# A change to a kernel

A Trainium2 kernel in raw Bass. Each change is traced through the code before it is run; then its result is given, and at the end why.

## The inputs

From the reference program:

~~~python
kernel_name = 'mk_gnn_preln_d2_gnn_r8_d529f2'
~~~

The reference program's inputs, by name, type and shape:

~~~text
x: float32 [6250, 512]
src: int32 [100000]
dst: int32 [100000]
L0_gnn_W: float32 [8, 512, 64]
L0_gnn_att_w: float32 [8, 128]
L1_gnn_norm1_g: float32 [512]
L1_gnn_norm1_b: float32 [512]
L1_gnn_norm2_g: float32 [512]
L1_gnn_norm2_b: float32 [512]
L1_gnn_W_conv: float32 [512, 512]
L1_gnn_b_conv: float32 [512]
L1_gnn_Wq: float32 [512, 512]
L1_gnn_Wk: float32 [512, 512]
L1_gnn_Wv: float32 [512, 512]
L1_gnn_Wo: float32 [512, 512]
L1_gnn_proj: float32 [256, 64]
~~~

## The kernel

This version passes the check below. Parts that the changes do not touch are left out, as marked.

~~~python
from contextlib import ExitStack
import concourse.bass as bass
from concourse import mybir
P = 128
F32 = mybir.dt.float32
BF16 = mybir.dt.bfloat16
I32 = mybir.dt.int32
I16 = mybir.dt.int16
ALU = mybir.AluOpType
ACT = mybir.ActivationFunctionType
AX_X = mybir.AxisListType.X
N = 6250
E = 100000
D = 512
KD = D // P
H, O = 8, 64
TILES = (N + P - 1) // P
LAST = N - (TILES - 1) * P
HO = O + 1
ACC_W = H * HO
# ... lines 21 to 25 left out
COLS = 1024
# ... lines 27 to 40 left out
AD_W = 14 * D
assert EDGE_ROWS * EDGE_COLS == E and 2 * PAD_COLS >= LOT - 1 and 2 * TILES <= P and P * COLS == 1 << ALL_BITS
SB = COLS // P
LOTS = SB // 2
ROWS = -(-(E + TILES * (LOT - 1)) // COLS)
ROWS1 = -(-(E + TILES * (LOT1 - 1)) // COLS)
OFF = 128.0
BATCHES = ROWS // 2
# ... lines 49 to 53 left out
MAXN = 256
NT = MAXN // P
# ... lines 56 to 61 left out
        self.sem, self.names, self.n = sem, list(names), 0
# ... lines 63 to 68 left out
    def wait(self, engine, name):
        engine.wait_ge(self.sem, self.at[name])
def build(nc, x, src, dst, W0, att_w, norm1_g, norm1_b, norm2_g, norm2_b, W_conv, b_conv, Wq, Wk, Wv, Wo, proj, out):
    with ExitStack() as ctx:
# ... lines 73 to 76 left out
        def sem(name):
            return ctx.enter_context(nc.semaphore(name))
        v, s, g, pet = nc.vector, nc.scalar, nc.gpsimd, nc.tensor
# ... lines 80 to 85 left out
        acc = sb("acc", [P, TILES, ACC_W], F32)
        big = sb("big", [P, BIG_W], F32)
        minorA = sb("minorA", [P, SB, P], I16)
        minorB = sb("minorB", [P, SB, P], I16)
        nodeB = sb("nodeB", [P, SB, P], BF16)
        tables = sb("tables", [P, 2, LOTS, P], I32)
        tileA = tables[0:1, 0, :, :].rearrange("p a r -> p (a r)").rearrange("p (r a) -> p r a", a=LOTS)
        onehot = sb("onehot", [P, 2, SB, P], F32)
        onehotT0 = sb("onehotT0", [P, COLS], BF16)
        nodes_all = sb("nodes_all", [P, 2, COLS], BF16)
        tileB = tables[0:1, 1, :, :].rearrange("p a r -> p (a r)").bitcast(I16).rearrange("p (r b) -> p r b", b=SB)
        withinB = onehot[:, 1, :, :].rearrange("p b n -> p (b n)")
        tile_of_chunk = nodes_all[0:1, :, :].rearrange("p q c -> p (q c)").bitcast(I32).rearrange("p (r b) -> p r b", b=SB)
        def load_tiles(engine, table, row, first=0):
            _, tiles = nc.values_load_multi_w_load_instructions(
# ... lines 101 to 105 left out
        iota_row = sb("iota_row", [P, P], F32)
# ... lines 107 to 111 left out
        one_b = sb("one_b", [P, 1], BF16)
# ... lines 113 to 129 left out
        ident_b = ident_bf[:, :]
# ... lines 131 to 135 left out
        ad_flat = part_of(SB * D + SB // 2 * D, AD_W)
# ... lines 137 to 174 left out
        psA = pb("psA", [P, COLS], F32)
        psB = pb("psB", [P, COLS], F32)
        psCD = pb("psCD", [P, 3 * 512], F32)
        psC, psD = psCD[:, 0:COLS], psCD[:, COLS:3 * 512]
        psE = pb("psE", [P, 512], F32)
# ... lines 180 to 263 left out
        sortA = Sort("A", keysA, psA[:, :], wk1[:, 0:COLS // 2], sum(range(1, ROW_BITS + 1)))
# ... lines 265 to 269 left out
        DENSE_AT = {("A", 0): 14, ("A", 2): 5, ("A", 4): 5, ("A", 5): 1, ("A", 6): 4, ("A", 7): 1, ("A", 8): 4, ("A", 9): 2,
                    ("A", 10): 4, ("A", 11): 2, ("A", 12): 4}
        assert sum(DENSE_AT.values()) == TILES - 3
        block = ctx.enter_context(nc.Block())
        row_loaded = [sem("row_loaded0"), sem("row_loaded1")]
# ... lines 275 to 277 left out
        masks_in = [sem("masks_in0"), sem("masks_in1")]
# ... lines 279 to 292 left out
        weights_turned = sem("weights_turned")
        factors_ready = sem("factors_ready")
        scale_done = sem("scale_done")
        rescaled = sem("rescaled")
        weighted = sem("weighted")
        late_known = sem("late_known")
        late_weighted = sem("late_weighted")
        lot_ps = sem("lot_ps")
        onehot_b = onehot[:, :, :, :].rearrange("p q b n -> p (q b n)").bitcast(BF16)[:, 1::2].rearrange(
# ... lines 302 to 308 stand in the diff
        head_cols = acc_flat.rearrange("p (t h w) -> p t h w", t=TILES, w=HO)
        class Batch:
            def __init__(self, i, c):
                self.i, self.c, self.k = i, c, c % 2
            def ahead(self, n):
                return Batch(self.i, self.c + n)
            def __call__(self, per, plus):
                return self.c * per + plus if self.i is None else self.i * (2 * per) + (self.c * per + plus)
            def pair(self, per, plus):
# ... lines 318 to 320 left out
        def wait_count(engine, signal, value):
            if not isinstance(value, int) or value > 0:
                engine.wait_ge(signal, value)
        x_in = [sem(f"x_in{q}") for q in range(4)]
# ... lines 325 to 344 left out
        hout = ad_flat[:, 0:4 * D].rearrange("p (q d) -> p q d", q=4)
        hsq = rows[:, 4:8, :]
        hsum, hsqsum = rows[:, 0, :], rows[:, 1, :]
        hsum_ps, hsqsum_ps = psA[:, 0:D], psB[:, 0:D]
        sums_out = sem("sums_out")
        QUADS = TILES // 4
        assert TILES == 4 * QUADS + 1
        bnst = keyX[:, 0:6 * TILES].rearrange("p (t c) -> p t c", c=6)
        mean1, var1, dif1 = (keyX[:, 512 + 64 * n:512 + 64 * n + TILES] for n in range(3))
        def load_nodes(sp, r, q):
            sp.dma_start(nodes_all[:, q, :], slot_nodes[r, :].broadcast_to([P, COLS])).then_inc(row_loaded[q], 16)
        def load_masks(sp, b):
            sp.dma_start(breaks[:, b.k, 0:P], mask_table[bass.ds(b(P, 0), P), :]).then_inc(masks_in[b.k], 16)
            sp.dma_start(chunk_marks[0:H, b.k, :, :], chunk_table[:, bass.ds(b(CH, 0), CH)].unsqueeze(0)
                         .broadcast_to([H, 2, CH])).then_inc(masks_in[b.k], 16)
        def layer0_sync(sp):
# ... lines 361 to 366 left out
            def next_nodes(b, q):
                sp.wait_ge(onehotT_ready, b(2, q + 1))
                load_nodes(sp, bass.ds(b(2, q + 2), 1), q)
# ... lines 370 to 382 left out
            for q in range(2):
                sp.wait_ge(row_loaded[q], 16 * (BATCHES + 1))
            for k in range(2):
                sp.wait_ge(masks_in[k], 32 * ((BATCHES + 1 - k) // 2))
            sp.wait_ge(lot_added, ADD_CREDIT + ROWS * LOTS)
            for q in range(4):
                sp.dma_start(xin[:, q, :], x[q * P:(q + 1) * P, :]).then_inc(x_in[q], 16)
            sp.wait_ge(zeroed, 1)
            sp.dma_start(xlast[0:LAST, :], x[(TILES - 1) * P:N, :]).then_inc(x_last, 16)
            def store_x1(i, q):
                sp.wait_ge(x1_ready, i * 4 + (q + 1))
                sp.dma_start(x1_table[bass.ds(i * (4 * P) + q * P, P), :],
                             acc[:, bass.ds(i * 4 + q, 1), 0:D].rearrange("p a d -> p (a d)")).then_inc(x1_stored, 16)
            with sp.Fori(0, QUADS - 1) as i:
                for q in range(4):
                    store_x1(i, q)
                    sp.dma_start(xin[:, q, :], x[bass.ds(i * (4 * P) + (4 + q) * P, P), :]).then_inc(x_in[q], 16)
# ... lines 400 to 402 left out
            sp.dma_start(x1_table[(TILES - 1) * P:TILES * P, :], acc[:, TILES - 1, 0:D]).then_inc(x1_stored, 16)
            load_attention(sp)
            with sp.Fori(0, QUADS) as i:
                for q in range(4):
                    sp.wait_ge(h1_ready, i * 4 + (q + 1))
                    sp.dma_start(h1_table[bass.ds(i * (4 * P) + q * P, P), :], hout[:, q, :]).then_inc(h1_stored[q], 16)
# ... lines 409 to 411 left out
        def layer0_gpsimd(pool):
            def gather_batch(b, under_sort=False):
                for q in range(2):
# ... lines 415 to 417 left out
                    for a in range(LOTS):
                        pool.wait_ge(lot_ps, b(LB, q * LOTS + a + 1))
                        pool.sem_inc(hold, 1)
                        for u in (2 * a, 2 * a + 1):
                            g.indirect_dma_start(ring[:, b.k, q * SB + u, :], None, feat_table,
                                                 bass.IndirectOffsetOnAxis(ap=idx[:, 2 * b.k + q, u:u + 1], axis=0)).then_inc(rows_arrived[b.k], 16)
# ... lines 424 to 431 left out
            def scale_sums(t):
                row = head_cols[:, bass.ds(t, 1), :, 0:O].rearrange("p a h o -> p (a h) o")
                g.tensor_tensor(row, row, maxd[:, bass.ds(t, 1), :].rearrange("p a h -> p (a h)").unsqueeze(2)
                                .broadcast_to([P, H, O]), ALU.mult).then_inc(x_scaled, 1)
# ... lines 436 to 438 left out
        def layer0_scalar(act, link, links):
            def put_indices(minor_t, r, q, signal):
                s.copy(idx[:, q, :], minor_t[:, :, bass.ds(r, 1)].rearrange("p b a -> p (b a)")).then_inc(signal, 1)
# ... lines 442 to 446 left out
            def keep_onehot(b, q):
                act.wait_ge(turned_ps, b(2, q + 1))
                s.copy(onehot[:, q, :, :].rearrange("p b n -> p (b n)"), onehot_ps).then_inc(onehot_ready, 1)
# ... lines 450 to 464 left out
            def feed(b, this=None):
# ... lines 466 to 468 left out
                act.wait_ge(rows_arrived[b.k], b.pair(16 * CH, 16 * CH))
                act.sem_inc(hold, 1)
                wait_count(act, weights_turned, b(1, 0))
                s.copy(dst_logit.rearrange("p (c h) -> p c h", h=H), ring[:, b.k, :, ACC_W:ROW_W]).then_inc(dst_kept, 1)
                act.wait_ge(logit_done, b(1, 1))
                s.copy(logit, logit_ps).then_inc(logit_kept, 1)
# ... lines 475 to 509 left out
            def make_quads(first, last):
                with act.Fori(first, last) as i:
                    for q in range(4):
                        act.wait_ge(h_summed, i * 4 + (q - 3))
                        act.wait_ge(h1_stored[q], i * 16)
                        act.sem_inc(hold, 1)
# ... lines 516 to 518 left out
                        act.sem_inc(hold, 1)
# ... lines 520 to 537 left out
            act.wait_ge(h1_stored[0], 16 * QUADS)
            act.sem_inc(hold, 1)
# ... lines 540 to 544 left out
        def layer0_vector(dve, link, links):
            def make_onehotT(b, q):
                dve.wait_ge(row_loaded[q], b(16, 16))
                wait_count(dve, turned_ps, b(2, q - 1))
                v.tensor_scalar(onehotT[q], nodes_all[:, q, :], iota_col[:, 0:1], None,
                                ALU.is_equal).then_inc(onehotT_ready, 1)
# ... lines 551 to 556 left out
            def local_runs(b):
                dve.wait_ge(masks_in[b.k], b.pair(32, 32))
# ... lines 559 to 566 left out
            def carry_runs(b):
# ... lines 568 to 578 left out
                v.tensor_scalar(node_row[0:H, :], iota_row[0:H, :], first_node[:, bass.ds(b(1, 0), 1)], None,
                                ALU.is_equal).then_inc(carry_step, 1)
# ... lines 581 to 607 left out
            def weigh(b, a):
# ... lines 609 to 613 left out
                pair = ring[:, b.k, 2 * a:2 * a + 2, 0:ACC_W].rearrange("p b (h w) -> p b h w", w=HO)
# ... lines 615 to 625 left out
            def pass_batch(this, nxt):
                aft = nxt.ahead(1) if nxt else None
                if this:
                    tiles = load_tiles(dve, tileA, this(2, 0))
                for a in range(LB):
# ... lines 631 to 646 left out
                    if this:
                        add_lot(this, a, tiles[a % LOTS])
                        if a + 1 == LOTS:
                            tiles = load_tiles(dve, tileA, this(2, 1))
# ... lines 651 to 653 left out
            dve.sem_inc(lot_added, ADD_CREDIT)
# ... lines 655 to 662 left out
            dve.wait_ge(lot_added, ADD_CREDIT + ROWS * LOTS)
# ... lines 664 to 672 left out
            def row_moments(t):
                dve.wait_ge(x1_ready, t + 1)
                dve.sem_inc(hold, 1)
                v.bn_stats(bnst[:, bass.ds(t, 1), :].rearrange("p a c -> p (a c)"),
                           acc[:, bass.ds(t, 1), 0:D].rearrange("p a d -> p (a d)")).then_inc(normed, 1)
            for q in range(4):
                dve.wait_ge(x_in[q], 16)
# ... lines 680 to 682 left out
            with dve.Fori(1, QUADS) as i:
                for q in range(4):
                    dve.wait_ge(x_in[q], i * 16 + 16)
# ... lines 686 to 736 left out
        def layer0_tensor(pe, turn_fields):
# ... lines 738 to 774 left out
            def lot(b, a):
                q, psum = a // LOTS, (psA, psB)[a % 2]
# ... lines 777 to 789 left out
            def pass_batch(this, nxt):
                tiles = []
# ... lines 792 to 845 left out
        values = scratch(NT * H * (DH + 1)).rearrange("p (t h d) -> p t h d", t=NT, h=H)
        uk = scratch(H * NT * M).rearrange("p (h t m) -> p h t m", h=H, t=NT)
# ... lines 848 to 851 left out
        qf = oh_flat[:, 1024:2048].rearrange("p (q t m) -> p q t m", q=2, t=NT)
        attn = oh_flat[:, 0:NT * D].rearrange("p (t d) -> p t d", t=NT)
        look_f32 = look_flat.bitcast(F32)
        hA = look_f32[:, 0:NT * D].rearrange("p (t d) -> p t d", t=NT)
# ... lines 856 to 879 left out
        SDVE = Steps(sem("att_dve"), ["ones", "v0", "v1", "diag", "sel", "ones_mat"] + [f"mk{h}" for h in range(4)] +
# ... lines 881 to 890 left out
        shift_rows, bias_rows = (ad_flat[:, (4 + n) * D:(5 + n) * D] for n in range(2))
        shift_wide = rows2_flat[:, D:D + KD * P].rearrange("p (k m) -> p k m", k=KD)
        y_ps = psB[:, :].rearrange("p (q d) -> p q d", q=2)
# ... lines 894 to 899 left out
        rows_l1 = row_bufs((rows_flat, 4), (ad_flat[:, 6 * D:], 4), (rows2_flat, 2), (wk_flat, 2))
        RING1 = len(rows_l1) // LOTS
        CYCLE = 2 * RING1
        assert RING1 == 3
        class Row:
            def __init__(self, i, c):
                self.i, self.c, self.q, self.place = i, c, c % 2, c % RING1
            def __call__(self, per, plus):
                return self.c * per + plus if self.i is None else self.i * (CYCLE * per) + (self.c * per + plus)
            def turn(self, per, plus):
                n = self.c // RING1
# ... lines 911 to 918 stand in the diff
                do(Row(None, c))
            with engine.Fori(1 if first else 0, turns) as i:
                for c in range(CYCLE):
                    do(Row(i, c))
            for c in range(turns * CYCLE, ROWS1):
                do(Row(None, c))
        idx3 = sem("idx3")
        h_arrived = [[sem(f"h_arrived{q}{u}") for u in range(2)] for q in range(3)]
        onehot1_ready = sem("onehot1_ready")
        lot1_ps = sem("lot1_ps")
        lot1_added = sem("lot1_added")
# ... lines 930 to 935 left out
        rdeg = stat[:, 3, :]
        indc = stat[:, 1, :]
# ... lines 938 to 943 left out
        y_ready = sem("y_ready")
        y_kept = sem("y_kept")
        y_summed = sem("y_summed")
        g2_loaded = sem("g2_loaded")
        total_ps = sem("total_ps")
        diag2_ready = sem("diag2_ready")
        spread2_ps = sem("spread2_ps")
        bn2_step = sem("bn2_step")
        bn2_sd = sem("bn2_sd")
# ... lines 953 to 960 stand in the diff
        out_stored = [sem(f"out_stored{n}") for n in range(4)]
        scale_ps2, shift_ps2 = psB[:, 0:D], psB[:, D:2 * D]
        scale2, shift2, mean2, var2, sd2, g2c, b2c = (vecs[:, 28 + KD * n:28 + KD * (n + 1)] for n in range(7))
        spread2 = [ad_flat[:, (6 + n) * D:(7 + n) * D] for n in range(2)]
        obuf = rowsf[:, 4 * D:8 * D].rearrange("p (q d) -> p q d", q=4)
        tbuf = oh_flat[:, 0:4 * D].rearrange("p (q d) -> p q d", q=4)
        def w_by_block(w):
            return w.rearrange("(k p) d -> p k d", p=P)
        def row_of(vector):
            return vector.rearrange("(u c) -> u c", u=1)
        def wait_h1_stored(engine):
            for q in range(4):
                engine.wait_ge(h1_stored[q], 16 * (QUADS + (q == 0)))
        def load_attention(sp):
            for w, place in ((Wq, Wq_s), (Wk, Wk_s), (Wv, Wv_s)):
                sp.dma_start(place, w_by_block(w)).then_inc(Wqkv_loaded, 16)
            for u in range(2):
                sp.dma_start(proj_s[:, :, u, :], proj.rearrange("(t p) d -> p t d", p=P)).then_inc(proj_loaded, 16)
            for vector, place in ((norm1_g, g1c), (norm1_b, b1c)):
                sp.dma_start(place, vector.rearrange("(k p) -> p k", p=P), allow_slow_non_contiguous=True).then_inc(vec_loaded, 16)
        def layer1_sync(sp):
# ... lines 982 to 987 left out
            sp.dma_start(bias_rows, row_of(b_conv).broadcast_to([P, D])).then_inc(bc_loaded, 16)
            SPE.wait(sp, "wo")
            for vector, place in ((norm2_g, g2c), (norm2_b, b2c)):
                sp.dma_start(place, vector.rearrange("(k p) -> p k", p=P), allow_slow_non_contiguous=True).then_inc(g2_loaded, 16)
            sp.wait_ge(lot1_added, ADD1_CREDIT + ROWS1 * SB)
            for q in range(2):
                sp.dma_start(h_in[:, q, :], h1_table[q * P:(q + 1) * P, :]).then_inc(hc_in[q], 16)
            def load_x1(t):
                sp.dma_start(x1_places[t % AHEAD], x1_table[t * P:(t + 1) * P, :]).then_inc(x1_in[t % AHEAD], 16)
            for t in range(AHEAD):
                load_x1(t)
            with sp.Fori(0, DENSE_PAIRS - 1) as i:
                for q in range(2):
                    sp.wait_ge(y_ready, i * 2 + (q + 1))
                    sp.dma_start(h_in[:, q, :], h1_table[bass.ds(i * (2 * P) + (2 + q) * P, P), :]).then_inc(hc_in[q], 16)
# ... lines 1003 to 1007 left out
            for t in range(TILES):
# ... lines 1009 to 1011 left out
                if t + AHEAD < TILES:
                    load_x1(t + AHEAD)
            for q in range(4):
                sp.wait_ge(out_stored[q], 16 * (QUADS + (q == 0)))
        def layer1_gpsimd(pool):
            pool.wait_ge(h1_ready, SCRATCH // ACC_W)
            pool.wait_ge(hA_ready, NT)
# ... lines 1019 to 1023 left out
            pool.sem_inc(hold, 1)
            def gather_row(r):
                pool.wait_ge(idx3, r(1, 1))
                if r.i is None and r.c == RING1 - 1:
                    SPE.wait(pool, "aT")
                for hf in range(2):
                    pool.wait_ge(lot1_ps, r(SB, 4 * hf + 4))
                    pool.sem_inc(hold, 1)
                    for b in range(4 * hf, 4 * hf + 4):
                        g.indirect_dma_start(rows_l1[LOTS * r.place + b // 2][:, b % 2 * D:(b % 2 + 1) * D], None, h1_table,
                                             bass.IndirectOffsetOnAxis(ap=idx[:, r.place, b:b + 1], axis=0)).then_inc(h_arrived[r.place][hf], 16)
            for c in range(CYCLE):
                gather_row(Row(None, c))
            with pool.Fori(1, ROWS1 // CYCLE) as i:
                for c in range(CYCLE):
                    gather_row(Row(i, c))
            for c in range(ROWS1 // CYCLE * CYCLE, ROWS1):
                gather_row(Row(None, c))
            pool.wait_ge(lot1_added, ADD1_CREDIT + ROWS1 * SB)
# ... lines 1043 to 1045 left out
            def add_y(t, q, n=P):
                y = acc[0:n, bass.ds(t, 1), 0:D].rearrange("p a d -> p (a d)")
                g.tensor_tensor(ysum[0:n, :], ysum[0:n, :], y, ALU.add).then_inc(y_summed, 1)
                g.tensor_tensor(ysum2[0:n, :], ysum2[0:n, :], ysq[0:n, q, :], ALU.add).then_inc(y_summed, 1)
            with pool.Fori(0, DENSE_PAIRS) as i:
                for q in range(2):
                    pool.wait_ge(y_kept, i * 2 + (q + 1))
                    pool.sem_inc(hold, 1)
                    add_y(i * 2 + q, q)
                    pool.wait_ge(y_summed, i * 4 + (2 * q + 2))
                    pool.sem_inc(hold, 1)
            pool.wait_ge(y_kept, TILES)
            add_y(TILES - 1, 0, LAST)
            for t in range(TILES):
                q = t % 4
                pool.wait_ge(shifted, t + 1)
                pool.wait_ge(x1_in[t % AHEAD], x1_in_from[t % AHEAD] + 16 * (t // AHEAD + 1))
                if t >= 4:
                    pool.wait_ge(out_stored[q], 16 * (t // 4))
                g.tensor_tensor(obuf[:, q, :], tbuf[:, q, :], x1_places[t % AHEAD], ALU.add).then_inc(out_ready, 1)
        def layer1_scalar(act, link, links, put_indices):
            for c in range(RING1):
# ... lines 1068 to 1070 left out
            for h in hs:
# ... lines 1072 to 1075 left out
                done(s.copy(uk[:, h, :, :].rearrange("p t m -> p (t m)"), (psA, psB)[h // 2 % 2][:, h % 2 * 512:h % 2 * 512 + 512]), f"uk{h}")
            SDVE.wait(act, "bk")
            SACT.wait(act, f"uk{H - 1}")
            for h in hs:
                for t in range(NT):
                    ins = s.activation(uk[:, h, t, :], uk[:, h, t, :], ACT.Exp, bias=bias_k[:, 2 * h + t:2 * h + t + 1])
                done(ins, f"ek{h}")
            def exp_q(h):
                SDVE.wait(act, f"bq{h}")
                if h >= 2:
                    SPE.wait(act, f"qfT{h - 2}")
                for t in range(NT):
                    ins = s.activation(qf[:, h % 2, t, :], (psA, psB)[h // 2 % 2][:, h % 2 * 512 + t * M:h % 2 * 512 + (t + 1) * M],
# ... lines 1089 to 1092 left out
            for h in hs:
# ... lines 1094 to 1096 left out
                done(s.copy(qfT[:, h % 2, :, :].rearrange("p t n -> p (t n)"), psC[:, h % 2 * 512:h % 2 * 512 + 512]), f"qfT{h}")
                if h < H - 2:
                    exp_q(h + 2)
            SPE.wait(act, "aT")
            done(s.copy(attnT.rearrange("p k n -> p (k n)"), psA[:, :]), "aT")
            SPE.wait(act, "wo")
            done(s.copy(hattn.rearrange("p t d -> p (t d)"), psB[:, :]), "wo")
            def next_indices(r):
                for u in range(2):
# ... lines 1106 to 1112 stand in the diff
                    act.wait_ge(conv_ps, t - 1)
                s.copy(aggT[:, q, :], psC[:, q * 512:(q + 1) * 512]).then_inc(aggT_ready, 1)
            def keep_y(t, q, first=False):
                act.wait_ge(y_ready, t + 1)
                act.sem_inc(hold, 1)
                if not first:
                    act.wait_ge(y_summed, t * 2 - 2)
                s.activation(ysq[:, q, :], acc[:, bass.ds(t, 1), 0:D].rearrange("p a d -> p (a d)"),
                             ACT.Square).then_inc(y_kept, 1)
# ... lines 1122 to 1133 left out
        def layer1_vector(dve, link, links):
            done = SDVE.done
            dve.wait_ge(x1_stored, 16 * TILES)
            done(v.memset(values, 1.0), "ones")
            SDVE.wait(dve, "ones")
            for t, ps in enumerate((psD, psE)):
# ... lines 1140 to 1142 left out
            done(v.tensor_copy(dg, psC[:, 512:544]), "diag")
            done(v.tensor_copy(select_last, ident[:, P - 1:P].broadcast_to([P, P])), "sel")
            done(v.memset(ones_mat, 1.0), "ones_mat")
            def half_bank(h):
                return (psA, psB)[h // 2 % 2][:, h % 2 * 512:h % 2 * 512 + 512]
# ... lines 1148 to 1159 left out
            done(v.tensor_copy(colsum, psC[:, 0:8]), "sums")
            dve.wait_ge(vec_loaded, 32)
            SDVE.wait(dve, "sums")
# ... lines 1163 to 1172 left out
            v.tensor_copy(shift_wide, shift_c.unsqueeze(2).broadcast_to([P, KD, P])).then_inc(bn1_shift, 1)
# ... lines 1174 to 1176 left out
            done(v.tensor_reduce(km8[0:H, :], psC[0:H, 0:P], AX_X, ALU.max), "km")
            SDVE.wait(dve, "km")
            done(v.tensor_scalar(kmd[0:H, :], ident[0:H, 0:H], km8[0:H, :], None, ALU.mult), "kmd")
            SPE.wait(dve, "kmB")
            done(v.scalar_tensor_tensor(bias_k.rearrange("p (h t) -> p h t", t=NT),
                                        psC[:, 512:512 + H].unsqueeze(2).broadcast_to([P, H, NT]), -1.0,
                                        dg[:, 16:32].rearrange("p (h t) -> p h t", t=NT), ALU.mult, ALU.subtract), "bk")
            def max_q(h):
                SPE.wait(dve, f"uq{h}")
                m = mxq[:, 2 * h:2 * h + 2]
                done(v.tensor_reduce(m, half_bank(h).rearrange("p (t m) -> p t m", t=NT), AX_X, ALU.max), f"mq{h}")
                SDVE.wait(dve, f"mq{h}")
# ... lines 1189 to 1193 left out
            def keep_kv(h):
# ... lines 1195 to 1197 left out
                done(v.tensor_copy(kvs[:, h % 2, :, :], psD[:, h % 2 * 256:h % 2 * 256 + MT * (DH + 1)]
# ... lines 1199 to 1208 left out
            step(v.tensor_copy(shift_rows, psE[:, :]))
            assert k[0] == SHIFT_ROW
            for h in hs:
# ... lines 1212 to 1216 left out
                    keep_kv(h + 1)
                    shift_q(h + 1)
                SPE.wait(dve, f"at{h}")
                av = psE[:, h % 2 * 256:h % 2 * 256 + NT * (DH + 1)].rearrange("p (t d) -> p t d", t=NT)
                z = zden[:, 2 * (h % 2):2 * (h % 2) + 2]
                done(v.tensor_scalar(z, av[:, :, DH], KEPS, None, ALU.add), f"zd{h}")
                SDVE.wait(dve, f"zd{h}")
                done(v.reciprocal(z, z), f"zr{h}")
                SDVE.wait(dve, f"zr{h}")
# ... lines 1226 to 1233 stand in the diff
            def make_onehot(r):
                v.tensor_tensor(onehot[:, r.q, :, :], node_numbers.unsqueeze(1).broadcast_to([P, SB, P]),
                                nodeB[:, :, bass.ds(r(1, 0), 1)].broadcast_to([P, SB, P]),
                                ALU.is_equal).then_inc(onehot1_ready, 1)
            SPE.wait(dve, "aT")
            make_onehot(Row(None, 0))
            dve.wait_ge(Wc_loaded, 16)
            for kk in range(KD):
                step(v.tensor_scalar(Wc_s[:, kk, :], Wc_s[:, kk, :], scale_c[:, kk:kk + 1], None, ALU.mult))
            SPE.wait(dve, "wo")
            step(v.memset(acc_flat[:, SCRATCH:SCRATCH + KD * MAXN], 0.0))
            SPE.wait(dve, "last")
            step(v.memset(acc_flat[:, SELECT_AT:], 0.0))
# ... lines 1247 to 1252 stand in the diff
                        tiles = load_tiles(dve, tile_of_chunk, r(1, 0), b)
                    if b == 2:
                        dve.wait_ge(lot1_ps, r(SB, LOT1_CREDIT))
# ... lines 1256 to 1267 stand in the diff
                if not first:
                    dve.wait_ge(aggT_ps, t - 1)
                v.tensor_scalar(aggn[:, q, :], acc[:, bass.ds(t, 1), 0:D].rearrange("p a d -> p (a d)"),
                                rdeg[:, bass.ds(t, 1)], None, ALU.mult).then_inc(aggn_ready, 1)
            def make_y(t, q, loads, first=False):
                y = acc[:, bass.ds(t, 1), 0:D].rearrange("p a d -> p (a d)")
                dve.wait_ge(conv_ps, t + 1)
                if not first:
                    dve.wait_ge(y_ready, t - 1)
                v.scalar_tensor_tensor(y_ps[:, q, :], shift_rows, indc[:, bass.ds(t, 1)], psA[:, q * 512:(q + 1) * 512],
# ... lines 1278 to 1285 left out
            for t in range(NT):
                average(t + 2, t)
                link(make_y(t, t, 16, True))
                v.tensor_tensor(acc[:, t, 0:D], acc[:, t, 0:D], hattn[:, t, :], ALU.add).then_inc(y_ready, 1)
# ... lines 1290 to 1305 left out
            step2(v.tensor_scalar(mean2, psA[:, 0:KD], 1.0 / N, None, ALU.mult))
            step2(v.tensor_tensor(shift2, mean2, mean2, ALU.mult))
            step2(v.tensor_scalar(var2, psA[:, KD:2 * KD], 1.0 / N, None, ALU.mult))
# ... lines 1309 to 1321 left out
            def finish(t, q, first=False):
                if not first:
                    dve.wait_ge(out_ready, t - 3)
                v.tensor_tensor(tbuf[:, q, :], acc[:, bass.ds(t, 1), 0:D].rearrange("p a d -> p (a d)"), scale_ps2,
# ... lines 1326 to 1330 left out
            with dve.Fori(1, QUADS) as i:
# ... lines 1332 to 1334 left out
        def layer1_tensor(pe):
            done = SPE.done
            pe.sem_inc(lot1_ps, LOT1_CREDIT)
            pe.wait_ge(hA_ready, NT)
# ... lines 1339 to 1390 left out
            SDVE.wait(pe, "v1")
            for k in range(KD):
                ins = pet.matmul(psE[:, :], shift_wide[:, k, :], Wc_s[:, k, :], start=(k == 0), stop=(k == KD - 1))
            ins.then_inc(bn1_ps, 1)
            SDVE.wait(pe, f"mk{H - 1}")
            done(pet.transpose(psC[0:H, 0:P], mxk, ident), "kmT")
            SDVE.wait(pe, "kmd")
            done(pet.matmul(psC[:, 512:512 + H], ones_mat[0:H, :], kmd[0:H, :], start=True, stop=True), "kmB")
            SACT.wait(pe, f"uk{H - 1}")
            def sum_kv(h):
                SDVE.wait(pe, f"kf{h}")
                SDVE.wait(pe, f"kv{h - 1}" if h >= 1 else "diag")
                for mt in range(MT):
                    c = h % 2 * 256 + mt * (DH + 1)
                    for t in range(NT):
                        ins = pet.matmul(psD[:, c:c + DH + 1], uk[:, h, t, mt * P:(mt + 1) * P], values[:, t, h, :],
                                         start=(t == 0), stop=(t == NT - 1))
# ... lines 1408 to 1411 left out
            for h in hs:
                SDVE.wait(pe, f"qf{h}")
                if h >= 2:
                    SACT.wait(pe, f"qfT{h - 2}")
                else:
                    SDVE.wait(pe, "bk")
                for mt in range(MT):
                    for t in range(NT):
                        c = h % 2 * 512 + mt * MAXN + t * P
                        ins = pet.transpose(psC[:, c:c + P], qf[:, h % 2, t, mt * P:(mt + 1) * P], ident)
# ... lines 1422 to 1429 left out
                SDVE.wait(pe, f"kv{h}")
                if h >= 1:
                    SDVE.wait(pe, f"at{h - 1}")
                else:
                    pe.wait_ge(bn1_step, SHIFT_ROW)
                for t in range(NT):
                    c = h % 2 * 256 + t * (DH + 1)
                    for mt in range(MT):
                        ins = pet.matmul(psE[:, c:c + DH + 1], qfT[:, h % 2, mt, t * P:(t + 1) * P], kvs[:, h % 2, mt, :],
                                         start=(mt == 0), stop=(mt == MT - 1))
                done(ins, f"at{h}")
            SDVE.wait(pe, f"at{H - 1}")
            SACT.wait(pe, f"eq{H - 1}")
            for k in range(KD):
                for t in range(NT):
                    ins = pet.transpose(psA[:, k * MAXN + t * P:k * MAXN + (t + 1) * P], attn[:, t, k * P:(k + 1) * P], ident)
            done(ins, "aT")
            SACT.wait(pe, "aT")
            pe.wait_ge(Wo_loaded, 16)
            for t in range(NT):
                for k in range(KD):
# ... lines 1451 to 1469 stand in the diff
                    pe.wait_ge(aggT_ready, t - 1)
                for k in range(KD):
                    ins = pet.transpose(psC[:, q * 512 + k * P:q * 512 + (k + 1) * P], aggn[:, q, k * P:(k + 1) * P], ident)
                ins.then_inc(aggT_ps, 1)
            def convolve(t, q, first=False):
                pe.wait_ge(aggT_ready, t + 1)
                if not first:
                    pe.wait_ge(y_step, t * 2 - 3)
                for k in range(KD):
                    ins = pet.matmul(psA[:, q * 512:(q + 1) * 512], aggT[:, q, k * P:(k + 1) * P], Wc_s[:, k, :],
# ... lines 1480 to 1492 left out
            for n, total in enumerate((ysum, ysum2)):
                for k in range(KD):
                    ins = pet.matmul(psA[:, n * KD + k:n * KD + k + 1], total[:, k * P:(k + 1) * P], ones[:, 0:1],
                                     start=True, stop=True)
            ins.then_inc(total_ps, 1)
            for n, row in enumerate((scale_ps2, shift_ps2)):
# ... lines 1499 to 1502 left out
        def _(sp):
            for edge_end, place in ((src, wk1), (dst, wk2)):
                sp.dma_start(place[0:EDGE_ROWS, 0:EDGE_COLS].bitcast(I32),
# ... lines 1506 to 1508 left out
            sp.dma_start(attb.rearrange("p h a o -> p (h a o)"),
                         att_w.rearrange("h a -> (h a)").rearrange("(u c) -> u c", u=1).broadcast_to([P, H * 2 * O])
                         ).then_inc(w0_loaded, 16)
            sp.wait_ge(keys_loaded, 32)
            for a in range(0, TILES - 1, 12):
                sp.dma_start(acc[:, a:a + 12, 0:D],
                             x[a * P:(a + 12) * P, :].rearrange("(t p) d -> p t d", p=P)).then_inc(x_loaded[min(a // 12, 2)], 16)
            sp.wait_ge(consts, N_CONST)
            sp.dma_start(acc[0:LAST, TILES - 1, 0:D], x[(TILES - 1) * P:N, :]).then_inc(x_loaded[2], 16)
            with sp.Fori(0, DENSE_PAIRS) as i:
                for q in range(2):
                    sp.wait_ge(feat_ready, i * 2 + (q + 1))
                    sp.dma_start(feat_table[bass.ds(i * (2 * P) + q * P, P), :], fbuf[:, q, :]).then_inc(feat_stored[q], 16)
# ... lines 1522 to 1533 left out
        def _(pool):
# ... lines 1535 to 1558 left out
        def _(act):
            links = [0]
            def link(ins):
                links[0] += 1
                ins.then_inc(act_link, 1)
                act.wait_ge(act_link, links[0])
# ... lines 1565 to 1586 left out
            def make_h(t, q):
                s.activation(hbuf[:, q, :], acc[:, bass.ds(t, 1), 0:D].rearrange("p a d -> p (a d)"), ACT.Relu,
                             scale=stat[:, 3, bass.ds(t, 1)], bias=stat[:, 1, bass.ds(t, 1)]).then_inc(h_ready, 1)
            def copy_hT(t, q, first=False):
# ... lines 1591 to 1593 left out
                s.copy(hTbuf[:, q, :], psC[:, 0:D]).then_inc(hT_ready, 1)
            def copy_feat(t, q, stores):
                act.wait_ge(feat_ps, t + 1)
                s.copy(alphas[:, bass.ds(t, 1), :], psE[:, 0:2 * H].rearrange("p (a c) -> p a c", a=1)).then_inc(alphas_kept, 1)
                act.wait_ge(alphas_kept, t + 1)
                if stores is not None:
                    act.wait_ge(feat_stored[q], stores * 16)
                    act.sem_inc(hold, 1)
                s.copy(fbuf[:, q, ACC_W:ROW_W], alphas[:, bass.ds(t, 1), H:2 * H].rearrange("p a c -> p (a c)"))
                s.copy(fbuf[:, q, 0:ACC_W].rearrange("p (h w) -> p h w", w=HO)[:, :, 0:O],
                       psB[:, q * D:(q + 1) * D].rearrange("p (h o) -> p h o", h=H)).then_inc(feat_ready, 1)
# ... lines 1605 to 1628 left out
            for kind, n in ORDER[:-1]:
                tiles = DENSE_AT.get((kind, n), 0)
# ... lines 1631 to 1642 left out
        def _(dve):
            links = [0]
            def link(ins):
                links[0] += 1
                ins.then_inc(dve_link, 1)
                dve.wait_ge(dve_link, links[0])
# ... lines 1649 to 1651 left out
            v.tensor_copy(ident_b, ident).then_inc(dve_link, 1)
# ... lines 1653 to 1684 left out
            def mark_tiles(high, low, turn):
                if turn > 1:
                    dve.wait_ge(ends_crossed, turn - 1)
                for field, marked, width in ((high, high_marks, TILE_HIGH), (low, low_marks, TILE_LOW)):
                    for a in range(width):
                        v.tensor_scalar(marked[:, :, a, :], field.rearrange("p (n c) -> p n c", c=TOGETHER), float(a), None,
                                        ALU.is_equal).then_inc(ends_marked, 1)
# ... lines 1692 to 1788 left out
            def slot_fields(sorted_keys, other, minor_t, node_t, tile_t, turns, first, within):
# ... lines 1790 to 1827 left out
                if first:
                    row0 = count[0:1, :, 0]
                    v.tensor_copy(row0, psB[0:1, 0:P:2]).then_inc(nodes_out, 1)
# ... lines 1831 to 1878 left out
            for q in range(2):
                dve.wait_ge(row_loaded[q], 16)
                v.tensor_scalar(onehotT[q], nodes_all[:, q, :], iota_col[:, 0:1], None, ALU.is_equal).then_inc(onehotT_ready, 1)
# ... lines 1882 to 1885 left out
        def _(pe):
# ... lines 1887 to 1925 left out
            pe.sem_inc(lot_ps, RING_CREDIT)
# ... lines 1927 to 1937 left out
            for kind, n in ORDER:
                tiles = DENSE_AT.get((kind, n), 0)
# ... lines 1940 to 1946 left out
            def turn_fields(srt, turn):
                pe.wait_ge(srt.step, srt.last_step)
                if turn == 1:
                    pe.wait_ge(row_end, 1)
                    pe.wait_ge(feat_ready, TILES)
                    pet.matmul(psE[:, 0:1], shift_down, segment[:, COLS - 1:COLS], start=True, stop=True).then_inc(row_joined, 1)
# ... lines 1953 to 1959 left out
            pet.matmul(psE[0:H, P:P + P // 2], ones[0:1, :], count[0:1, :, 0], start=True, stop=True).then_inc(nodes_spread, 1)
# ... lines 1961 to 1979 left out
~~~

## The check

Each version is built for the chip and then run in the instruction-level simulator with its race detector on. The run must end, and the outputs must be finite and agree with the reference within bounds. A version can fail by a data race, a semaphore race, a deadlock, NaN or inf, wrong values, a read of memory that it has not written, or a refusal by the build. The simulator fills memory that was never written with NaN and refuses most reads of bytes that still belong to an earlier tile.

## Change 1, to the kernel above

~~~diff
--- before.py
+++ after.py
@@ -302,7 +302,8 @@
             "p (q b n) -> p q b n", q=2, b=SB)
         lot_added = sem("lot_added")
         ADD_CREDIT = 2
-        LOT1_CREDIT, ADD1_CREDIT = 3 * SB, 3
+        LOT1_CREDIT, SUMS1 = 3 * SB, 6
+        ADD1_CREDIT = SUMS1
         RING_CREDIT = 2 * LB
         OWN = LB - 2
         RUN_STEPS, CARRY_STEPS, TOP_STEPS = 4, 6, 7
@@ -911,8 +912,27 @@
                 return n * per + plus if self.i is None else self.i * (2 * per) + (n * per + plus)
             def ahead(self, n):
                 return Row(self.i, self.c + n)
+        assert CYCLE * SB % SUMS1 == 0
         def lot1_sums(r, b):
-            return (psA, psB, psC)[(r.c * SB + b) % 3]
+            return (psA[:, 0:D], psA[:, D:2 * D], psB[:, 0:D], psB[:, D:2 * D], psD, psE[:, :])[(r.c * SB + b) % SUMS1]
+        CHUNKS1 = ROWS1 * SB
+        BLOCKS1 = -(-CHUNKS1 // P)
+        counts_ps, tile_cols = psC[:, 0:SB], psC[:, SB:SB + BLOCKS1]
+        node_numbers = psC[:, D:D + P]
+        countsT_ps = psC[:, 0:D].bitcast(BF16)
+        deg_ps = psC[:, D:D + TILES]
+        counts = minorA[:, :, :].rearrange("p b r -> p (b r)").bitcast(BF16)[:, 0:CHUNKS1]
+        countsT = ad_flat[:, 8 * D:9 * D].bitcast(BF16)
+        tile_row = tables[0:1, 0, :, :].rearrange("p a r -> p (a r)").bitcast(BF16)[:, 0:CHUNKS1]
+        tile_marks = onehotT0[:, 2 * P:2 * P + BLOCKS1 * TILES].rearrange(
+            "p (k t) -> p k t", t=TILES)
+        def count_blocks():
+            return [(k, min(P, CHUNKS1 - k * P)) for k in range(BLOCKS1)]
+        counted1 = sem("counted1")
+        counts_kept = sem("counts_kept")
+        deg_step = sem("deg_step")
+        DEG_AT = {name: n + 1 for n, name in enumerate(["tile_row", "tile_cols", "tile_marks", "countsT_ps", "countsT",
+                                                        "countsT_last", "deg"])}
         def each_row(engine, first, do):
             turns = ROWS1 // CYCLE
             for c in range(first, CYCLE if first else 0):
@@ -953,8 +973,9 @@
         x1_places = [place[:, n * D:(n + 1) * D] for place, count in
                      ((rows2_flat, 4), (wk_flat, 4), (ad_flat[:, 10 * D:], 4), (keys_flat[:, 2 * D:], 2)) for n in range(count)]
         AHEAD = len(x1_places)
-        x1_in = [sem(f"x1_in{n}") for n in range(AHEAD - 4)] + x_in
-        x1_in_from = [0] * (AHEAD - 4) + [16 * QUADS] * 4
+        x1_in = [sem(f"x1_in{n}") for n in range(AHEAD - 10)] + [arrived for pair in h_arrived for arrived in pair] + x_in
+        x1_in_from = ([0] * (AHEAD - 10) + [64 * len(range(place, ROWS1, RING1)) for place in range(RING1) for _ in range(2)] +
+                      [16 * QUADS] * 4)
         shifted = sem("shifted")
         scaled = sem("scaled")
         out_ready = sem("out_ready")
@@ -1106,7 +1127,14 @@
                     act.wait_ge(h_arrived[r.place][u], r.turn(64, 64))
                 act.sem_inc(hold, 1)
                 put_indices(minorB, r(1, RING1), r.place, idx3)
+                act.wait_ge(counted1, r(1, 1))
+                s.copy(counts[:, bass.ds(r(SB, 0), SB)], counts_ps).then_inc(counts_kept, 1)
             each_row(act, 0, next_indices)
+            act.wait_ge(deg_step, DEG_AT["countsT_ps"])
+            s.copy(countsT[:, 0:(BLOCKS1 - 1) * P], countsT_ps[:, 0:(BLOCKS1 - 1) * P]).then_inc(deg_step, 1)
+            left = count_blocks()[-1][1]
+            s.copy(countsT[0:left, (BLOCKS1 - 1) * P:BLOCKS1 * P],
+                             countsT_ps[0:left, (BLOCKS1 - 1) * P:BLOCKS1 * P]).then_inc(deg_step, 1)
             def turn_out(t, q, first=False):
                 act.wait_ge(aggT_ps, t + 1)
                 if not first:
@@ -1226,8 +1254,8 @@
                 done(v.tensor_tensor(attn[:, :, h * DH:(h + 1) * DH], av[:, :, 0:DH],
                                      z.unsqueeze(2).broadcast_to([P, NT, DH]), ALU.mult), f"at{h}")
             dve.wait_ge(acc_cleared, 1)
-            dve.sem_inc(lot1_added, ADD1_CREDIT)
-            node_numbers = psD[:, 0:P]
+            dve.sem_inc(lot1_added, ADD1_CREDIT - 1)
+            v.tensor_copy(tile_row, tileB.rearrange("p r b -> p (r b)")[:, 0:CHUNKS1]).then_inc(deg_step, 1)
             step(v.memset(acc_flat[:, SCRATCH + KD * MAXN:SELECT_AT], 0.0))
             link(v.tensor_copy(tile_of_chunk, tileB))
             link(v.tensor_copy(node_numbers, iota_row[:, :]))
@@ -1247,6 +1275,11 @@
             SACT.wait(dve, "wo")
             for t in range(NT):
                 done(v.tensor_tensor(hattn[:, t, :], hattn[:, t, :], psE[:, :], ALU.subtract), f"hat{t}")
+            SDVE.wait(dve, f"hat{NT - 1}")
+            dve.sem_inc(lot1_added, 1)
+            dve.wait_ge(deg_step, DEG_AT["tile_cols"])
+            v.tensor_tensor(tile_marks, iota_row[:, 0:TILES].unsqueeze(1).broadcast_to([P, BLOCKS1, TILES]),
+                                      tile_cols.unsqueeze(2).broadcast_to([P, BLOCKS1, TILES]), ALU.is_equal).then_inc(deg_step, 1)
             def add_row(r):
                 for b in range(SB):
                     if b % 4 == 0:
@@ -1256,12 +1289,13 @@
                         make_onehot(r.ahead(1))
                     dve.wait_ge(lot1_added, r(SB, b + ADD1_CREDIT))
                     dve.wait_ge(lot1_ps, r(SB, b + 1 + LOT1_CREDIT))
-                    d = acc[:, bass.ds(tiles[b % 4], 1), 0:D + 1].rearrange("p a d -> p (a d)")
-                    v.tensor_tensor(d, d, lot1_sums(r, b)[:, 0:D + 1], ALU.add).then_inc(lot1_added, 1)
+                    d = acc[:, bass.ds(tiles[b % 4], 1), 0:D].rearrange("p a d -> p (a d)")
+                    v.tensor_tensor(d, d, lot1_sums(r, b), ALU.add).then_inc(lot1_added, 1)
             each_row(dve, 0, add_row)
             dve.wait_ge(lot1_added, ADD1_CREDIT + ROWS1 * SB)
-            link(v.tensor_scalar(indc, acc[:, :, D], 1.0, None, ALU.min))
-            link(v.tensor_scalar(rdeg, acc[:, :, D], 1.0, None, ALU.max))
+            dve.wait_ge(deg_step, DEG_AT["deg"])
+            link(v.tensor_scalar(indc, deg_ps, 1.0, None, ALU.min))
+            link(v.tensor_scalar(rdeg, deg_ps, 1.0, None, ALU.max))
             link(v.reciprocal(rdeg, rdeg))
             dve.wait_ge(bc_loaded, 16)
             def average(t, q, first=False):
@@ -1451,19 +1485,34 @@
                     ins = pet.matmul(psB[:, t * 512:(t + 1) * 512], attnT[:, k, t * P:(t + 1) * P], Wo_s[:, k, :],
                                      start=(k == 0), stop=(k == KD - 1))
             done(ins, "wo")
+            pe.wait_ge(deg_step, DEG_AT["tile_row"])
+            for k, n in count_blocks():
+                ins = pet.matmul(tile_cols[0:n, k:k + 1], tile_row[:, k * P:k * P + n], one_b[0:1, :], start=True, stop=True)
+            ins.then_inc(deg_step, 1)
             SACT.wait(pe, "wo")
             done(pet.matmul(psE[:, :], select_last, hattn[:, NT - 1, :], start=True, stop=True), "last")
             def sum_row(r):
                 pe.wait_ge(onehot1_ready, r(1, 1))
+                wait_count(pe, counts_kept, r(1, 0))
                 for b in range(SB):
-                    psum = lot1_sums(r, b)
+                    ins = pet.matmul(counts_ps[:, b:b + 1], onehot_b[:, r.q, b, :], one_b[:, :], start=True, stop=True)
+                ins.then_inc(counted1, 1)
+                for b in range(SB):
                     if b % 4 == 0:
                         pe.wait_ge(h_arrived[r.place][b // 4], r.turn(64, 64))
-                    pe.wait_ge(lot1_added, r(SB, b + ADD1_CREDIT - 2))
-                    pet.matmul(psum[:, 0:D], onehot[:, r.q, b, :], rows_l1[LOTS * r.place + b // 2][:, b % 2 * D:(b % 2 + 1) * D],
-                               start=True, stop=True)
-                    pet.matmul(psum[:, D:D + 1], onehot_b[:, r.q, b, :], one_b[:, :], start=True, stop=True).then_inc(lot1_ps, 1)
+                    pe.wait_ge(lot1_added, r(SB, b + ADD1_CREDIT - SUMS1 + 1))
+                    pet.matmul(lot1_sums(r, b), onehot[:, r.q, b, :], rows_l1[LOTS * r.place + b // 2][:, b % 2 * D:(b % 2 + 1) * D],
+                               start=True, stop=True).then_inc(lot1_ps, 1)
             each_row(pe, 0, sum_row)
+            pe.wait_ge(counts_kept, ROWS1)
+            for k, n in count_blocks():
+                ins = pet.transpose(countsT_ps[0:n, k * P:(k + 1) * P], counts[:, k * P:k * P + n], ident_b)
+            ins.then_inc(deg_step, 1)
+            pe.wait_ge(deg_step, DEG_AT["countsT_last"])
+            for k, n in count_blocks():
+                ins = pet.matmul(deg_ps, countsT[0:n, k * P:(k + 1) * P], tile_marks[0:n, k, :], start=(k == 0),
+                                 stop=(k == BLOCKS1 - 1))
+            ins.then_inc(deg_step, 1)
             def turn(t, q, first=False):
                 pe.wait_ge(aggn_ready, t + 1)
                 if not first:
~~~

### Trace

1. Hunks in order.
   - Credits: `ADD1_CREDIT` goes from 3 to `SUMS1` = 6.
   - `lot1_sums`: six one-bank sums (psA twice, psB twice, psD, psE). psC bank 0 gets `counts_ps` (cols 0-7), `tile_cols` (from col 8) and `countsT_ps`. psC bank 1 gets `node_numbers` (D:D+128) and `deg_ps` (D:D+49). New SBUF views lie over minorA, ad_flat 8D:9D, tables and onehotT0. New semaphores: counted1, counts_kept, deg_step.
   - `x1_in`: six fresh semaphores are replaced by the `h_arrived` ones.
   - Scalar: copies counts per row, then two `countsT` copies.
   - Vector: `tile_row` copy, credit 5 now and 1 later, `tile_marks`, D-wide adds, degrees read from `deg_ps`.
   - Tensor: `tile_cols`, per-row counts, one matmul per chunk, closing transposes and degree matmuls.

2. Credits. For chunk j, PE waits `r(SB, b + ADD1_CREDIT - SUMS1 + 1)`, that is lot1_added >= j+1. Five credits admit j=0..4. j=5 is `psE` and needs the sixth, which `dve.sem_inc(lot1_added, 1)` gives after `SDVE.wait(dve, f"hat{NT - 1}")`, so the psE readers are done. j=6 needs 7, so add 0 is done and its bank is free. The vector side waits j+6, the previous add. PE issues "last" before j=5, so there is no cycle. Closed.

3. deg_step order is tile_row 1 (DVE), tile_cols 2 (PE), tile_marks 3 (DVE), countsT_ps 4 (PE), 5 and 6 (ACT), deg 7 (PE). PE reaches step 4 only after waits on adds that DVE issues after `tile_marks`. The Trainium skill's PSUM page says VectorE's queue is strict FIFO. The names therefore hold.

4. `x1_in` reuse. Each `h_arrived[place][hf]` gains 4*16 = 64 per row, and `x1_in_from` uses `64 * len(range(place, ROWS1, RING1))` in the same place-then-half order: 14 entries, 4+6+4. SP's loads start after lot1_added is full, so every gather has landed. ACT's last-row wait on `h_arrived` may be issued after SP's increments, but its value was already met by the gathers alone. Closed on value.

5. New SBUF views. LOT1 is in left-out lines; a value of 128 would give ROWS1 = 104, CHUNKS1 = 832, BLOCKS1 = 7. On those numbers counts fit in 1024 bf16, `countsT` needs 896 of 1024, and tile_marks ends at 256+343 = 599 of 1024. `countsT` at ad_flat 8D lies in the gather buffers, but ACT writes it after `countsT_ps`, which PE signals behind all its row matmuls, and MATMULs complete in program order. Closed.

6. psC bank 0 at row 0. PE writes `counts_ps` after only `pe.wait_ge(onehot1_ready, r(1, 1))`, because `wait_count(pe, counts_kept, 0)` emits nothing. onehot1_ready reached 1 straight after "aT". DVE's `tile_marks` reads `tile_cols` in the same bank after the hat subtractions. Does anything order the two? PE does not wait for deg_step 3 before row 0's counts, and DVE does not wait for counted1. The columns differ (0-7 against 8 up), so the bytes do not overlap, but the PSUM page says a PE write with a VectorE read in one bank and quadrant collides whatever the address. ACT's copy of `counts_ps` for row 0 is unordered with that read as well. Row 1's counts come after chunk 7, which needs lot1_added 8 and so lies behind `tile_marks`. The exposure is row 0 only, and may not overlap in time.

7. psC bank 1. `node_numbers` is written by `link(v.tensor_copy(node_numbers, iota_row[:, :]))`, after attention's psC uses. It is read by every `make_onehot`. `deg_ps` overwrites its first 49 columns at the end. Is the last `make_onehot` finished by then? In `add_row`, `if b == 2:` is followed by the lot1_ps wait and `make_onehot(r.ahead(1))`. The line numbers (1254, 1255, 1256) leave no room for a guard, so the last row also makes a one-hot for row ROWS1, reading `node_numbers`.

8. What PE awaits on the last row. For b=7, j = 8*ROWS1 - 1, it waits lot1_added >= 8*ROWS1. Less the 6 credits, that is 8*ROWS1 - 6 adds, so the last row's b=0 and b=1 only. The extra `make_onehot` comes next on DVE, after add b=1 and before add b=2. PE then waits `counts_kept` = ROWS1 (ACT, fed by counted1), transposes, waits `countsT_last` (ACT) and issues `pet.matmul(deg_ps, ...)`. ACT's copies wait for PE and gathers, never for this one-hot. onehot1_ready would reach ROWS1+1 on its completion, but no printed wait asks for that.

9. So DVE reading psC[:, D:D+128] and PE writing psC[:, D:D+49] touch the same bytes with no order between them. The one-hot's output is never used, so values are unharmed, but the accesses race. Before the change `node_numbers` sat in psD, which no layer-1 sum wrote, so the surplus read was harmless.

10. Remaining places. `counts_ps` is handed over by counted1 and counts_kept. `deg_ps` is read after `DEG_AT["deg"]`. Transposes write bf16 into a bf16 view, at unit step and even length. Counts and tile numbers are small enough for bf16. No illegal operand shows.

11. Forecast: the deg_ps overwrite against the surplus `make_onehot` read is an unordered same-byte PSUM access in every schedule. The row-0 bank sharing of step 6 is a second, earlier candidate of the same kind. A data race is expected, with values otherwise sound.

Verdict before the run: it fails with a data race (chance of passing: 14 in 100).

### Result

The version failed with a data race.

~~~text
PsumBankConflict: PSUM bank conflict (core 0): DVE READ(psCD) and the earlier PE WRITE(psCD) both use PSUM bank 4, partitions 0-31, and nothing orders them: the earlier instruction is PE instruction #5164 and engine DVE is only synchronized with PE instructions through #5156.
Prior Instruction I-9373 :  PE Matmult out=[dt.float32@psCD_set+7:[[1536, 128], [1, 1]]] in=[dt.bfloat16@one_b_set:[[1, 128], [1, 1]], dt.bfloat16@onehot_set+1793:[[4096, 128], [2, 128]]] start_tensor_calc=True stop_tensor_calc=True tile_size=(128, 128) tile_position=(0, 0)  update:S[counted1]++1
Current Instruction I-5829 : DVE TensorTensor wait:S[deg_step]>=2 out=[dt.bfloat16@onehotT0_set+256:[[1024, 128], [1, 343]]] in=[dt.float32@iota_row_set:[[128, 128], [0, 7], [1, 49]], dt.float32@psCD_set+8:[[1536, 128], [1, 7], [0, 49]]] op=AluOpType.is_equal  update:S[deg_step]++1
~~~

## Trying a fix

Step 6 found it: row 0's `counts_ps` matmul, PE #5164, is unordered with DVE's `tile_marks` read of psCD+8 in bank 4; DVE knows PE only through #5156. PE must await `tile_marks`. Step 9's `deg_ps` overwrite has the same slip and needs `onehot1_ready` at ROWS1 + 1.

~~~diff
--- before.py
+++ after.py
@@ -1492,4 +1492,5 @@
             SACT.wait(pe, "wo")
             done(pet.matmul(psE[:, :], select_last, hattn[:, NT - 1, :], start=True, stop=True), "last")
+            pe.wait_ge(deg_step, DEG_AT["tile_marks"])
             def sum_row(r):
                 pe.wait_ge(onehot1_ready, r(1, 1))
@@ -1510,4 +1511,5 @@
             ins.then_inc(deg_step, 1)
             pe.wait_ge(deg_step, DEG_AT["countsT_last"])
+            pe.wait_ge(onehot1_ready, ROWS1 + 1)
             for k, n in count_blocks():
                 ins = pet.matmul(deg_ps, countsT[0:n, k * P:(k + 1) * P], tile_marks[0:n, k, :], start=(k == 0),
~~~

PE now writes `counts_ps` only after `tile_cols` has been read; "last" is issued before the wait, so the hat subtractions can run and no cycle forms. One initial one-hot plus one per row gives ROWS1 + 1, and the final one needs only earlier sums, so the second wait is reachable. The remaining risk is a fault in the new SBUF views that rests on left-out lines and that the first error hid. Chance of passing: 80 in 100.

The patched version stopped with an error in the simulator.

~~~text
RuntimeError: Attempt to update semaphore #217 h_arrived00 but it's being used by a software dma
~~~

### A second try, on top of the first

The bank conflict no longer shows; the first try's waits stand, and an error that the conflict hid now stops the run. Semaphore #217, `h_arrived00`, is incremented by `g.indirect_dma_start` in `gather_row`, a software DMA. `x1_in` also hands it to `sp.dma_start` in `load_x1`, and the simulator refuses that update. Step 4 checked only the values. The line set off by the change is `x1_in`, with all six `h_arrived` entries at fault. Six fresh ones would leave three more semaphores than before the change. `row_loaded` and `masks_in` are incremented by `sp.dma_start` in the printed loaders and drained by SP at 16 * (BATCHES + 1) and 32 * ((BATCHES + 1 - k) // 2). Reusing these four beside six fresh ones keeps the total one below the original.

~~~diff
--- before.py
+++ after.py
@@ -974,6 +974,6 @@
                      ((rows2_flat, 4), (wk_flat, 4), (ad_flat[:, 10 * D:], 4), (keys_flat[:, 2 * D:], 2)) for n in range(count)]
         AHEAD = len(x1_places)
-        x1_in = [sem(f"x1_in{n}") for n in range(AHEAD - 10)] + [arrived for pair in h_arrived for arrived in pair] + x_in
-        x1_in_from = ([0] * (AHEAD - 10) + [64 * len(range(place, ROWS1, RING1)) for place in range(RING1) for _ in range(2)] +
+        x1_in = [sem(f"x1_in{n}") for n in range(AHEAD - 8)] + row_loaded + masks_in + x_in
+        x1_in_from = ([0] * (AHEAD - 8) + [16 * (BATCHES + 1)] * 2 + [32 * ((BATCHES + 1 - k) // 2) for k in range(2)] +
                       [16 * QUADS] * 4)
         shifted = sem("shifted")
~~~

All fourteen entries are now incremented by SP DMAs, and 6 + 2 + 2 + 4 matches AHEAD. SP itself waited for the reused counts before layer 1, so the new increments are ordered after those counted. The risk is that a left-out loader adds to `row_loaded` or `masks_in` beyond the drained total, which would let an `x1_in` wait pass early, or that another hidden fault follows in the degree code. Chance of passing: 82 in 100.

The patched version passed the check.

The run confirms that both reported faults are gone; the version was not run on a chip. The patch cures them, but row 0's sums now wait for the `hattn` subtractions, so the early start from the first five credits is lost; `tile_marks` could move ahead of `SPE.wait(dve, "last")`. The `onehot1_ready` wait was not tested alone. That the drained counts are the final totals rests partly on left-out loaders.

## Why change 1 failed

The skill's PSUM page decides the first fault: two engines may not use one bank and quadrant unordered, even at different columns. Before the change `tile_cols` did not exist, and each count was column D of a chunk's sum, handed over by `lot1_ps` and `lot1_added`.

The second fault is one of kind. The skill's DMA page says that DMAs from GpSimd are software-generated and those from SP hardware-generated. The simulator refuses an update from elsewhere of a semaphore that a software DMA uses; no run shows what a chip would do with that sharing. Before the change the SP loads had ten fresh semaphores and the four of `x_in`, which SP's own loads increment.

A chip does not arbitrate, and a read that overlaps can return wrong data. Whether the first pair overlaps is unsettled: DVE still has a memset and the `hattn` subtractions after "last".

The trace in hindsight. Step 6 found the reported pair, but step 11 led with another: "the deg_ps overwrite against the surplus `make_onehot` read". Step 6's reason that `wait_count(pe, counts_kept, 0)` "emits nothing" is false: with `first` 0 every looped row is `Row(i, c)`, so the value is not an `int` and a wait is emitted; at 0 it holds nothing back, so the finding stands.

Step 4 "Closed on value" and missed that the gathers and SP's loads are DMAs of different kinds. Its values and its order of places are right.

The other numbers recount correctly: row 1's counts follow chunk 7, which needs 8, so two adds. The last chunk needs 8*ROWS1 - 6 adds.

Step 5 rested on left-out `LOT1`; the message's 7 by 49 operand supports BLOCKS1 = 7.

No run reported the `deg_ps` race. By the printed lines step 9 holds, and the patched version orders that pair through `onehot1_ready`.

To carry over. When a change packs a second PSUM result into a bank, check order between every access to the first and every access to the second by another engine, reads and writes alike, also on the first loop trip, where a wait for zero holds nothing back. Disjoint columns in one bank and quadrant are no protection. When a semaphore is reused, check which kind of DMA increments it as well as its count.
